# A change to a kernel

A Trainium2 kernel in raw Bass. Each change is traced through the code before it is run; then its result is given, and at the end why.

## The inputs

From the reference program:

~~~python
kernel_name = 'mk_hybrid_d2_jaxref_r8_c460b9'
~~~

The reference program's inputs, by name, type and shape:

~~~text
L0_attn_a_x: float32 [1, 2048, 256]
L0_attn_a_Wq: float32 [256, 256]
L0_attn_a_Wk: float32 [256, 256]
L0_attn_a_Wv: float32 [256, 256]
L0_attn_a_Wo: float32 [256, 256]
L0_attn_b_Wq: float32 [256, 256]
L0_attn_b_Wk: float32 [256, 256]
L0_attn_b_Wv: float32 [256, 256]
L0_attn_b_Wo: float32 [256, 256]
L0_ffn_w_gate: float32 [1024, 256]
L0_ffn_w_up: float32 [1024, 256]
L0_ffn_w_down: float32 [256, 1024]
L1_attn_a_W_attn: float32 [256, 768]
L1_attn_a_W_proj: float32 [256, 256]
L1_attn_a_lambda_q1: float32 [256]
L1_attn_a_lambda_k1: float32 [256]
L1_attn_a_lambda_q2: float32 [256]
L1_attn_a_lambda_k2: float32 [256]
L1_attn_b_Wkv: float32 [256, 64]
L1_attn_b_Wkup: float32 [64, 256]
L1_attn_b_Wvup: float32 [64, 256]
L1_attn_b_Wq: float32 [256, 256]
L1_attn_b_Wqr: float32 [256, 64]
L1_attn_b_Wkr: float32 [64, 64]
L1_attn_b_Wo: float32 [256, 256]
L1_ffn_weight: float32 [256, 256]
L1_ffn_scale: float32 [256]
~~~

## The kernel

This version passes the check below. Parts that the changes do not touch are left out, as marked.

~~~python
from contextlib import ExitStack
import numpy as np
import concourse.bass as bass
from concourse import mybir
F32 = mybir.dt.float32
F32R = mybir.dt.float32r
BF16 = mybir.dt.bfloat16
I32 = mybir.dt.int32
ALU = mybir.AluOpType
ACT = mybir.ActivationFunctionType
AX = mybir.AxisListType
P = 128
T, D, HID = 2048, 256, 1024
H, DH = 16, 16
NB = T // P
CH = 512
NC = T // CH
BPC = CH // P
KD = D // P
HG = 4
NG = H // HG
NP = HG // 2
VW = DH + 1
HALF = 64
SROWS = 3 * DH
KROWS = SROWS + 2
ROPE = 64
LATENT = 64
LN_EPS = 1e-5
EPS = 1e-7
LOWEST = -3.0e38
LAMBDA_INIT = 0.2
DIFF_SCALE = (D // H // 2) ** -0.5
MAX_NORM = 0.99
LAG = 2
SETS = 3
PAIRS = 2
SLOTS = 3
AR_RING = 5
STACK_STEP = 5
SLACK = 9.0
class Count:
    def __init__(self, base=0):
        self.base, self.k = base, 0
    def next(self):
        self.k += 1
        return self.base + self.k
class Layer:
    def __init__(self, name, causal, zeros, rope, sem):
        self.name, self.causal, self.zeros, self.rope = name, causal, zeros, rope
        self.units, self.chunk_first, self.chunk_last = [], [], []
        for g in range(NG):
            for c in range(NC):
                self.chunk_first.append(len(self.units))
                for sb in range(BPC * (c + 1) if causal else NB):
                    self.units.append((g, c, sb, max(0, sb - BPC * c) * P if causal else 0))
                self.chunk_last.append(len(self.units) - 1)
        self.n_unit = len(self.units)
        self.n_group = self.n_unit // NG
        self.jobs = []
        for g in range(NG):
            for tb in range(NB):
                end = (tb + 1) * P if causal else T
                for i, s0 in enumerate(range(0, end, CH)):
                    w = min(CH, end - s0)
                    self.jobs += [(g, p, tb, i, s0, w, causal and s0 + w == end) for p in range(NP)]
        self.tiles = [(tb, i, s0, w) for g, p, tb, i, s0, w, _ in self.jobs if p == 0 and g == 0] if rope else []
        self.masked = [u for u in range(self.n_unit) if self.diagonal(u)]
        self.mask_no = {u: NP * n for n, u in enumerate(self.masked)}
        self.plan()
        s = lambda x: sem(f"{name}_{x}")
        self.stack_in = s("stack_in")
        self.ones_in = s("ones_in")
        self.max_rows_in = s("max_rows_in")
        self.rope_in = s("rope_in")
        self.slot_ready = s("slot_ready")
        self.slot_free = s("slot_free")
        self.neg_ready = s("neg_ready")
        self.rows_high = s("rows_high")
        self.shift_exp = s("shift_exp")
        self.rest_ready = s("rest_ready")
        self.rest_used = s("rest_used")
        self.score_ready = s("score_ready")
        self.exp_done = s("exp_done")
        self.mask_done = s("mask_done")
        self.pv_done = s("pv_done")
        self.out_saved = s("out_saved")
        self.out_read = s("out_read")
        self.chain = s("chain")
    def diagonal(self, u):
        _, c, sb, off = self.units[u]
        return self.causal and sb >= BPC * c
    def plan(self):
        width = lambda u: (CH - self.units[u][3]) / CH
        ones, done_at = [], []
        for n, (g, p, tb, i, s0, w, diag) in enumerate(self.jobs):
            ones.append(((1.24 if self.rope else 1.14) * w / CH + (0.34 if self.rope else 0.1), ("max", n)))
            if n + 1 == len(self.jobs) or self.jobs[n + 1][2] // BPC != tb // BPC:
                cell = g * NC + tb // BPC
                ones += [(0.35, ("neg", cell)), (0.8, ("mtr", cell))]
                done_at.append(sum(x[0] for x in ones))
        total = done_at[-1]
        twos, starts = [], []
        run = 0.0
        def two(cost, *step):
            nonlocal run
            twos.append((cost, step))
            run += cost
        for u in range(self.n_unit + LAG):
            if u in self.chunk_first:
                starts.append(run)
            if u < self.n_unit:
                for p in range(NP):
                    two((0.9 if self.rope else 0.3) * width(u) + 0.1, "score", u, p)
            if u >= LAG:
                two(1.05 * width(u - LAG) + 0.2, "pv", u - LAG)
        whole = run
        points = [(x, min(total, y + SLACK)) for x, y in zip(starts, done_at)] + [(whole, total)]
        hull = []
        for pt in points:
            while len(hull) > 1 and (hull[-1][1] - hull[-2][1]) * (pt[0] - hull[-2][0]) <= (pt[1] - hull[-2][1]) * (hull[-1][0] - hull[-2][0]):
                hull.pop()
            hull.append(pt)
        def target(x):
            for (x0, y0), (x1, y1) in zip(hull, hull[1:]):
                if x <= x1:
                    return y0 + (y1 - y0) * (x - x0) / (x1 - x0)
            return total
        steps, late, run, given, at = [], [], 0.0, 0.0, 0
        for cost, step in twos:
            while at < len(ones) and given < target(run + cost / 2):
                given += ones[at][0]
                steps.append(ones[at][1])
                at += 1
            if step[0] == "score" and step[1] in self.chunk_first and step[2] == 0:
                cell = self.chunk_first.index(step[1])
                while ("mtr", cell) in [x for _, x in ones[at:at + 200]]:
                    given += ones[at][0]
                    steps.append(ones[at][1])
                    at += 1
                if self.zeros:
                    if cell == 0:
                        steps.append(("rest",))
                    steps.append(("shift", cell))
            if late and late[0][0] <= run:
                steps.append(late.pop(0)[1])
            steps.append(step)
            run += cost
            if step[0] == "pv" and step[1] in self.chunk_last:
                assert not late
                cell = self.chunk_last.index(step[1])
                steps.append(("save", cell))
                late.append((run + 3.0, ("otr", cell)))
        steps += [x for _, x in ones[at:]]
        self.steps = steps + [x for _, x in late]
TAKES = {"max": 2, "mtr": 1, "otr": 1}
def build(nc, a, out):
    nc.disable_value_cache = True
    ctx = ExitStack()
    with ctx:
        def sb(name, shape, dt=F32):
            return ctx.enter_context(nc.sbuf_tensor(name, shape, dt))
        def sem(name):
            return ctx.enter_context(nc.semaphore(name))
        def sb_at(name, shape, dt, offset):
            return nc.alloc_sbuf_tensor_at(name, shape, dt, offset=offset)
        def next_offset():
            return (nc.sbuf_base + 31) // 32 * 32
        X = sb("X", [P, NB, D])
        HT = sb("HT", [P, NC, KD, CH])
        ON = HT[:].rearrange("p c k t -> p (c k t)").rearrange("p (b d) -> p b d", d=D)
        VO = sb("VO", [P, NB * H * VW + 2 * DH - VW])
        VALL = VO[:, 0:NB * H * VW].rearrange("p (b h d) -> p b h d", h=H, d=VW)
        VALUES = VALL[:, :, :, 0:DH]
        v_tile = lambda b, h: VO[:, (b * H + h) * VW:(b * H + h) * VW + 2 * DH]
        q_at = next_offset()
        QR = sb("QR", [P, 2 * NP * T], F32R)
        QF = sb_at("QF", [P, 2 * NP * T], F32, q_at)
        k_at = next_offset()
        KR = sb("KR", [P, 2 * NP * T], F32R)
        KF = sb_at("KF", [P, 2 * NP * T], F32, k_at)
        PF = sb("PF", [P, SETS * HG * CH])
        PT = PF[:].rearrange("p (u j t) -> p u j t", u=SETS, j=HG)
        wa_at = next_offset()
        WA = sb("WA", [P, 6144])
        RQ = sb_at("RQ", [P, 2, T], F32R, wa_at)
        wb_at = next_offset()
        WB = sb("WB", [P, 4096])
        RK = sb_at("RK", [P, 2, T], F32R, wb_at)
        WC = sb("WC", [P, 3072])
        MASK = sb("MASK", [P, CH], BF16)
        JUNK = sb("JUNK", [P, BPC * D], BF16)
        OS = sb("OS", [P, CH])
        IDF = sb("IDF", [P, P])
        IDP = sb("IDP", [P, 2, P], BF16)
        MKP = sb("MKP", [P, 2, P], BF16)
        ONE = sb("ONE", [P, 1])
        CNT = sb("CNT", [P, NB])
        CNTI = sb("CNTI", [P, NB], I32)
        ZLAST = sb("ZLAST", [P, 1])
        MP = sb("MP", [P, NC + 1, NC, 2 * NP * BPC])
        MX = sb("MX", [P, NC, 2 * NP * BPC])
        MRH = sb("MRH", [2 * NP * BPC, P], F32R)
        MRL = sb("MRL", [2 * NP * BPC, P], F32R)
        EM = sb("EM", [P, 2, BPC, HG])
        TV = sb("TV", [P, 2, BPC, HG, DH])
        TZ = sb("TZ", [P, 2, BPC, HG])
        RZ = sb("RZ", [P, BPC, HG])
        ST = sb("ST", [P, BPC, 6])
        MV = sb("MV", [P, BPC, 2])
        NW = sb("NW", [P, 8, BPC])
        LAM = sb("LAM", [P, 8])
        QSC = sb("QSC", [P, 1])
        SEL = sb("SEL", [P, 2])
        PS = ctx.enter_context(nc.psum_tensor("PS", [P, 8 * CH], F32))
        bank = lambda b, n=CH, o=0: PS[:, b * CH + o:b * CH + o + n]
        GT = QF[:, 0:4096].rearrange("p (m t) -> p m t", t=CH)
        LNH = QF[:, 4096:6144].rearrange("p (x b d) -> p x b d", x=2, d=D)
        OT = QF[:, 6144:8192].rearrange("p (x k t) -> p x k t", x=2, k=KD)
        TH = PF[:, 0:1024].rearrange("p (x t) -> p x t", x=2)
        TA = PF[:, 1024:2048].rearrange("p (x t) -> p x t", x=2)
        Y2 = PF[:, 2048:3072].rearrange("p (b d) -> p b d", d=D)
        CUM = PF[:, 2048:4096].rearrange("p (x k t) -> p x k t", x=2, k=KD)
        CKV = PF[0:LATENT, 3072:4096].rearrange("p (x t) -> p x t", x=2)
        VH = PF[:, 4096:5120].rearrange("p (k t) -> p k t", k=KD)
        VS = PF[:, 5120:6144].rearrange("p (x t) -> p x t", x=2)
        STG = PF[:, 4096:6144].rearrange("p (x i t) -> p x i t", x=2, i=2)
        FS = PF[:, 0:(NB - 1) * D].rearrange("p (b d) -> p b d", d=D)
        TRI = PF[:, (NB - 1) * D:(NB - 1) * D + P]
        ONES = PF[:, (NB - 1) * D + P:NB * D]
        VREST = [WC[:, BPC * D * c:BPC * D * (c + 1)].rearrange("p (b d) -> p b d", d=D) for c in range(NC - 1)]
        VREST.append(WB[:, 0:BPC * D].rearrange("p (b d) -> p b d", d=D))
        COS = KF[0:ROPE, 4096:4096 + T]
        SIN = KF[0:ROPE, 4096 + T:4096 + 2 * T]
        RA = WA[0:ROPE, 5120:6144].rearrange("p (x t) -> p x t", x=2)
        WGT = WA[:, 0:2048].rearrange("p (k m) -> p k m", k=KD)
        WUT = WA[:, 2048:4096].rearrange("p (k m) -> p k m", k=KD)
        WDT = WA[:, 4096:6144].rearrange("p (m d) -> p m d", d=D)
        sq = lambda w, o: w[:, o:o + KD * D].rearrange("p (k n) -> p k n", k=KD)
        W0 = {x: sq(WB, 512 * i) for i, x in enumerate(("q", "k", "v", "o"))}
        WL = {x: sq(WB, 2048 + 512 * i) for i, x in enumerate(("q", "k", "v", "o"))}
        WAT = WB[:, 0:1536].rearrange("p (k n) -> p k n", k=KD)
        W1A = {"q": sq(WB, 1536), "k": sq(WB, 2048), "v": WAT[:, :, 2 * D:3 * D], "o": sq(WA, 4096)}
        W2 = {"q": sq(WC, 0), "o": sq(WC, 512)}
        WN = sq(WC, 1024)
        SCALE = WC[:, 1536:1792]
        WKV = WC[:, 1792:1920].rearrange("p (k n) -> p k n", k=KD)
        WQR = [WC[:, 1920 + 128 * i:2048 + 128 * i].rearrange("p (k n) -> p k n", k=KD) for i in range(2)]
        WKR = [WC[0:LATENT, 2176 + 64 * i:2240 + 64 * i] for i in range(2)]
        WKUP = WC[0:LATENT, 2304:2560]
        WVUP = WC[0:LATENT, 2560:2816]
        AR = [WA[:, 4096 + CH * n:4096 + CH * (n + 1)] for n in range(4)] + [WC[:, 1792:2304]]
        ARS = [HT[:, c].rearrange("p k t -> p (k t)") for c in range(NC)]
        NAT = {"gate": QF[:, 0:2048].rearrange("p (m d) -> p m d", d=D),
               "up": QF[:, 2048:4096].rearrange("p (m d) -> p m d", d=D),
               "down": QF[:, 6144:8192].rearrange("p (r m) -> p r m", r=KD)}
        NATL = {x: PF[:, 2048 + 512 * i:2048 + 512 * (i + 1)].rearrange("p (e d) -> p e d", e=KD) for i, x in enumerate(("q", "k", "v", "o"))}
        LV = WC[:, 2048:3072].rearrange("p (i d) -> p i d", d=D)
        L0 = Layer("a", True, True, False, sem)
        L1 = Layer("b", False, False, False, sem)
        L2 = Layer("c", True, False, True, sem)
        scr = {(L.name, w): nc.dram_tensor(f"parts_{L.name}_{w}", (2, D, T), F32, kind="Internal").ap()
               for L in (L0, L1, L2) for w in "qk"}
        scr_ar = nc.dram_tensor("rope_scores", (NB, P, T), F32, kind="Internal").ap()
        scr_r = {w: nc.dram_tensor(f"rope_parts_{w}", (2, ROPE, T), F32, kind="Internal").ap() for w in "qk"}
# ... lines 266 to 297 left out
        def each(*kinds):
            return [(k, c) for k in kinds for c in range(NC)]
        def wave(*kinds):
            return [(kinds[i], c) for t in range(2 * len(kinds) + NC) for i in range(len(kinds)) for c in [t - 2 * i] if 0 <= c < NC]
# ... lines 302 to 304 left out
        PROGRAM = [("in", start), ("A", None), ("", wave("o0", "ffn", "lin", "ffn") + each("p1")), ("B", None),
                   ("", wave("o1", "hyp", "p2") + each("ar")), ("C", None), ("", wave("o2", "hypout"))]
        HAS_NORM = {"in", "o0", "ffn", "lin", "o1", "hyp", "o2"}
        OUTW = {"o0": W0["o"], "o1": W1A["o"], "o2": W2["o"], "lin": WL["o"]}
        PROJ = {"p0": (L0, W0, T ** -0.5), "p1": (L1, W1A, None), "p2": (L2, W2, (DH + ROPE) ** -0.5)}
        N_TRANSPOSED = 16
        BANKS = {"in": (0, 0), "wt": (0, N_TRANSPOSED), "rest": (0, NB // 2), "p0": (4, 2), "p1": (4, 2), "p2": (8, 3), "o0": (2, 2), "o1": (2, 2), "o2": (2, 2),
                 "ffn": (18, 0), "lin": (6, 2), "hyp": (2, 0), "hypout": (2, 0)}
        ar_banks = lambda c: (BPC * (c + 1), 0)
        D_COUNT, A_COUNT, HT_AT = {}, {}, []
        NORM_OF = {}
        d_total, a_total = 0, 0
        for kind, steps in PROGRAM:
# ... lines 318 to 321 left out
            for i, (k, c) in enumerate(steps):
                steps[i] = (k, c, d_total, a_total)
                d_banks, a_banks = ar_banks(c) if k == "ar" else BANKS[k]
                d_total += d_banks
                a_total += a_banks
# ... lines 327 to 340 left out
        L_KEY = {"a": "A", "b": "B", "c": "C"}
        block = ctx.enter_context(nc.Block())
        STACK_DMAS = 16 * 12
        ROW_DMAS = 16 * 8
        ROPE_DMAS = 16 * 8
        PARTS_ORDER = [("q", 0), ("q", 1), ("k", 0), ("k", 1)]
        N_CONST = 9
        ROPE_PARTS = ((0, 0), (0, 1), (1, 0))
        passed = {n: sem(f"passed_{n}") for n in ("sp", "pool", "dve")}
        def settled(name, engine):
            engine.sem_inc(passed[name], 1)
        @block.sync
        def _(sp):
# ... lines 354 to 369 left out
            def project(kind, c, d0):
                L = PROJ[kind][0]
                t = slice(c * CH, (c + 1) * CH)
                tiles = [(scr[L.name, w][:, e * P:(e + 1) * P, t], P) for w, e in PARTS_ORDER]
                if L.rope:
                    tiles += [(scr_r[w][:, :, t], ROPE) for w in "qk"]
                for i, (dst, rows) in enumerate(tiles):
                    if i == 0 and c > 0:
                        parts_in_dram(L, c - 1)
                    n = parts.next() - 1
                    if rows == P:
                        sp.wait_ge(d_free, d0 + i + 1)
                    else:
                        sp.wait_ge(rope_split, rope_parts.next())
                    sp.dma_start(dst.rearrange("i f t -> f i t"), STG[0:rows, n % 2, :, :]).then_inc(parts_out[n % 2], 16)
# ... lines 385 to 387 left out
                    if c > 0:
                        load_chunk(L, c - 1, range(3 * i // len(tiles), 3 * (i + 1) // len(tiles)))
                        if L.rope and i < 4:
                            load_rope(L, c - 1, range(i, i + 1))
                parts_at[L.name, c] = parts.k
            def load_stacks(L, group, parity, t=slice(0, T), pieces=range(3)):
                for n in pieces:
                    for dst, w, i in ((QR, "q", (0, 0, 1)[n]), (KR, "k", (0, 1, 0)[n])):
                        x = scr[L.name, w][i, bass.ds(group * (HG * DH), HG * DH), t].rearrange("(q h d) t -> h d q t", q=NP, h=2)
                        for h in range(2):
                            rows = slice(HALF * h + n * DH, HALF * h + (n + 1) * DH)
                            y = dst[rows, bass.ds(parity * (NP * T), NP * T)].bitcast(F32)
                            sp.dma_start(y.rearrange("d (q t) -> d q t", q=NP)[:, :, t], x[h]).then_inc(L.stack_in, 16)
            def parts_in_dram(L, c):
                for i in range(2):
                    sp.wait_ge(parts_out[i], 16 * ((parts_at[L.name, c] + 1 - i) // 2))
            def load_chunk(L, c, pieces=range(3)):
                if c > 0 and len(pieces) and pieces[0] == 0:
                    sp.wait_ge(L.stack_in, c * STACK_DMAS)
                load_stacks(L, 0, 0, slice(c * CH, (c + 1) * CH), pieces)
            def max_rows(L, parity, c, ring):
                sp.wait_ge(L.slot_free, ring)
                settled("sp", sp)
                for i, src in enumerate((MRH, MRL)):
                    for x in range(2 * NP):
                        h, q = x // NP, x % NP
                        row = HALF * h + SROWS + i
                        dst = QR[row:row + 1, bass.ds(parity * (NP * T) + (q * T + c * CH), CH)].bitcast(F32)
                        sp.dma_start(dst.rearrange("o (b t) -> o b t", t=P), src[x * BPC:(x + 1) * BPC, :].bitcast(F32))\
                            .then_inc(L.max_rows_in, 16)
            def ar_load(L, n):
                tb, i, s0, w = L.tiles[n % len(L.tiles)]
                sp.dma_start(AR[n % AR_RING][:, 0:w], scr_ar[tb, :, s0:s0 + w]).then_inc(ar_in[n % AR_RING], 16)
            def attention_steps(L):
# ... lines 422 to 427 left out
                for step in L.steps:
# ... lines 429 to 439 left out
                    if step[0] == "pv" and step[1] in stacks:
                        g, i = stacks[step[1]]
                        if i == 0:
                            sp.wait_ge(L.pv_done, (g - 1) * L.n_group)
                            sp.wait_ge(L.stack_in, (g - 1 + NC) * STACK_DMAS)
                            settled("sp", sp)
                        load_stacks(L, g, g & 1, pieces=range(i, i + 1))
            def load_rope(L, c, pieces=range(4)):
                if c > 0 and pieces[0] == 0:
                    sp.wait_ge(L.rope_in, c * ROPE_DMAS)
                t = slice(c * CH, (c + 1) * CH)
                for n in pieces:
                    dst, w, i = ((RQ, "q", 0), (RK, "k", 0), (RQ, "q", 1), (RK, "k", 1))[n]
                    for h in range(2):
                        sp.dma_start(dst[HALF * h:HALF * (h + 1), i, t].bitcast(F32), scr_r[w][i, :, t]).then_inc(L.rope_in, 16)
            def rope_tiles(L, c, d0):
                if c == 0:
                    parts_in_dram(L, NC - 1)
                    load_rope(L, NC - 1)
                for n, (tb, i, s0, w) in enumerate(L.tiles):
                    if tb // BPC == c:
                        d0 += 1
                        sp.wait_ge(d_free, d0)
                        sp.dma_start(scr_ar[tb, :, s0:s0 + w], ARS[ar_place[n]][:, 0:w]).then_inc(ar_out[ar_place[n]], 16)
            def attention(L):
# ... lines 465 to 470 left out
                if L.rope:
                    half = NP * T
                    sp.dma_start(KR[SROWS:KROWS, half:2 * half].bitcast(F32), KR[SROWS:KROWS, 0:half].bitcast(F32)).then_inc(L.ones_in, 16)
                    for i in range(NC):
                        sp.wait_ge(ar_out[i], 16 * ar_place.count(i))
# ... lines 476 to 480 left out
            for kind, steps in PROGRAM:
                if steps is None:
                    attention(att[kind])
                    if kind == "A":
                        sp.wait_ge(L0.pv_done, L0.n_unit)
                        for dst, src in ((W2["q"], km(a["L1b_q"])), (W2["o"], km(a["L1b_o"])), (WN, km(a["hyp_w"])),
                                         (SCALE, a["hyp_scale"].partition_broadcast(P)),
# ... lines 488 to 498 left out
                for k, c, d0, a0 in steps:
# ... lines 500 to 502 left out
                    if (k, c) == ("p2", 0):
                        sp.wait_ge(L1.pv_done, L1.n_unit)
                        sp.dma_start(COS, a["cos"]).then_inc(rope_tab_in, 16)
                        sp.dma_start(SIN, a["sin"]).then_inc(rope_tab_in, 16)
# ... lines 507 to 516 left out
        def _(pool):
            g_ = nc.gpsimd
            order = Count()
            def link(ins):
                ins.then_inc(gp, 1)
                pool.wait_ge(gp, order.next())
            consts = Count()
            def constant(ins):
                ins.then_inc(const_ready, 1)
                pool.wait_ge(const_ready, consts.next())
# ... lines 527 to 532 left out
            for rows in (slice(0, HALF), slice(HALF, P)):
                link(g_.memset(IDP[rows], 0.0))
                ins = g_.affine_select(out=IDP[rows], in_=IDP[rows], compare_op=ALU.not_equal, fill=1.0, base=0,
                                       pattern=[[HALF, 2], [-1, P]], channel_multiplier=1)
                link(ins) if rows.start == 0 else constant(ins)
                link(g_.memset(MKP[rows], 0.0))
                ins = g_.affine_select(out=MKP[rows], in_=MKP[rows], compare_op=ALU.is_ge, fill=LOWEST, base=0,
                                       pattern=[[HALF, 2], [-1, P]], channel_multiplier=1)
                link(ins) if rows.start == 0 else constant(ins)
            constant(g_.memset(ONE[:], 1.0))
            constant(g_.memset(VO[:], 1.0))
# ... lines 544 to 550 left out
            def suffixes():
                pool.wait_ge(a_free, rest_a0)
                link(g_.memset(TRI, 1.0))
                link(g_.affine_select(out=TRI, in_=TRI, compare_op=ALU.is_gt, fill=0.0, base=0,
                                      pattern=[[-1, P]], channel_multiplier=1))
                link(g_.memset(ONES, 1.0))
                sums = FS.rearrange("p b (h d) -> p b h d", d=DH)
                g_.tensor_copy(sums[:, NB - 2], VALUES[:, NB - 1]).then_inc(fs_ready, 1)
                for n, b in enumerate(range(NB - 3, -1, -1)):
                    pool.wait_ge(fs_ready, n + 1)
                    g_.tensor_tensor(sums[:, b], sums[:, b + 1], VALUES[:, b + 1], ALU.add).then_inc(fs_ready, 1)
            def attention_steps(L):
                for step in L.steps:
                    if step[0] == "shift":
# ... lines 565 to 568 left out
                        settled("pool", pool)
                        rest = VREST[c][:, :, g * HG * DH:(g + 1) * HG * DH].rearrange("p b (j d) -> p b j d", d=DH)
                        g_.tensor_tensor(TV[:, c % 2], rest, EM[:, c % 2].unsqueeze(3).to_broadcast([P, BPC, HG, DH]), ALU.mult)\
                            .then_inc(L.rest_ready, 1)
                        count = CNT[:, BPC * c:BPC * (c + 1)].unsqueeze(2).to_broadcast([P, BPC, HG])
                        g_.tensor_tensor(TZ[:, c % 2], EM[:, c % 2], count, ALU.mult).then_inc(L.rest_ready, 1)
                    if step[0] == "score" and L.diagonal(step[1]):
                        _, u, q = step
                        off = L.units[u][3]
                        tile = PT[:, u % SETS, 2 * q:2 * q + 2, off:off + P]
                        pool.wait_ge(L.exp_done, NP * u + q + 1)
                        settled("pool", pool)
                        g_.affine_select(out=tile, in_=tile, compare_op=ALU.is_ge, fill=0.0, base=0,
                                         pattern=[[0, 2], [1, P]], channel_multiplier=-1).then_inc(L.mask_done, 1)
            for kind, steps in PROGRAM:
                if steps is None:
                    L = att[kind]
# ... lines 586 to 591 left out
                for k, c, d0, a0 in steps:
                    if (k, c) == ("p1", 0):
                        pool.wait_ge(w1_in, 16)
                        half = D // 2
                        for n, w in enumerate(("q", "k")):
                            for i in range(2):
                                dst = W1A[w].rearrange("p k (h i d) -> p k h i d", i=2, d=DH // 2)[:, :, :, i, :]
                                o = (2 * i + n) * half
                                src = WAT[:, :, o:o + half].rearrange("p k (h d) -> p k h d", d=DH // 2)
                                for kk in range(KD):
                                    g_.tensor_copy(dst[:, kk], src[:, kk]).then_inc(perm_done, 1)
        @block.tensor
        def _(pe):
            mm = nc.tensor.matmul
            nd, na = Count(), Count()
            def d_bank():
                n = nd.next() - 1
                if n >= 4:
                    pe.wait_ge(d_free, n - 3)
                return n % 4
            def a_bank():
                n = na.next() - 1
                if n >= 4:
                    pe.wait_ge(a_free, n - 3)
                return 4 + n % 4
            def over_k(dst, left, right, n=KD):
                for k in range(n):
                    ins = mm(dst, left(k), right(k), start=k == 0, stop=k == n - 1)
                return ins
            def rope_product(dst, h, left, l0, m, right, r0, n, r, start=True):
                rows = slice(HALF * h, HALF * (h + 1))
                i, k = ROPE_PARTS[r]
                return mm(dst, left[rows, i, l0:l0 + m], right[rows, k, r0:r0 + n], start=start and r == 0, stop=r == len(ROPE_PARTS) - 1)
            def weight_transposes():
                pe.wait_ge(w_nat_in, 16 * 7)
# ... lines 627 to 643 left out
            def norm_transposes(n):
                pe.wait_ge(norm_ready, n + 1)
                for k in range(KD):
                    b = a_bank()
                    for i in range(BPC):
                        ins = nc.tensor.transpose(bank(b, P, i * P), LNH[:, n % 2, i, k * P:(k + 1) * P], IDF[:])
                    ins.then_inc(a_ready, 1)
            def token_major(left, right, n_k, ring, ready, wide=2):
                for h in range(BPC // 2):
                    b = ring()
                    for i in range(2):
                        ins = over_k(bank(b, D, i * D), lambda k: left(k, 2 * h + i), right, n_k)
                    ins.then_inc(ready, 1)
            def main(k, c, d0, a0):
# ... lines 658 to 666 left out
                if k in ("p0", "p1"):
                    L, W, _ = PROJ[k]
# ... lines 669 to 676 left out
                if k == "p2":
                    L, W, _ = PROJ[k]
# ... lines 679 to 685 left out
                    for e in range(KD):
                        b = d_bank()
                        mm(bank(b), WKUP[:, e * P:(e + 1) * P], CKV[:, c % 2, :], start=True, stop=True).then_inc(d_ready, 1)
                    for i in range(2):
                        b = d_bank()
                        over_k(bank(b)[0:ROPE], lambda kk: WQR[i][:, kk, :], ht).then_inc(d_ready, 1)
                    for i in range(2):
                        b = d_bank()
                        mm(bank(b)[0:ROPE], WKR[i], CKV[:, c % 2, :], start=True, stop=True).then_inc(d_ready, 1)
                    token_major(lambda kk, i: CKV[:, c % 2, blk(i)], lambda kk: WVUP, 1, a_bank, a_ready)
                if k in ("o0", "o1", "o2"):
# ... lines 697 to 703 left out
                if k == "ffn":
# ... lines 705 to 708 left out
                    for h in range(BPC // 2):
                        b = d_bank()
                        for i in range(2):
                            for m in range(HID // P):
                                if h == 0 and i == 0:
                                    pe.wait_ge(d_free, d0 + 2 * m + 2)
                                ins = mm(bank(b, D, i * D), GT[:, m, blk(2 * h + i)], WDT[:, m, :], start=m == 0, stop=m == HID // P - 1)
                        ins.then_inc(d_ready, 1)
                if k == "lin":
                    for e in range(KD):
                        for w in ("v", "k", "q"):
                            b, ready = (a_bank(), a_ready) if w == "v" else (d_bank(), d_ready)
                            over_k(bank(b), lambda kk: WL[w][:, kk, e * P:(e + 1) * P], ht).then_inc(ready, 1)
                    pe.wait_ge(d_free, d0 + 2 * KD)
# ... lines 723 to 733 left out
            def rest_products():
                for n in range(NB // 2):
                    x = a_bank()
                    for i in range(2):
                        b = 2 * n + i
                        dst = bank(x, D, i * D)
                        if b < NB - 1:
                            pe.wait_ge(fs_ready, NB - 1 - b)
                            mm(dst, ONES, FS[:, b], start=True, stop=False)
                        ins = mm(dst, TRI, VALUES[:, b], start=b == NB - 1, stop=True)
                    ins.then_inc(a_ready, 1)
            def max_pair(L, n, slots):
                g, p, tb, i, s0, w, diag = L.jobs[n]
                masked = diag and not L.rope
                t0 = (g % 2 * NP + p) * T
                for h in range(2):
                    rows = slice(HALF * h, HALF * h + SROWS)
                    if slots[h][1]:
                        pe.wait_ge(L.slot_free, slots[h][1])
                    ins = mm(bank(slots[h][0], w), QR[rows, t0 + tb * P:t0 + (tb + 1) * P], KR[rows, t0 + s0:t0 + s0 + w],
                             start=True, stop=not masked)
                    if not masked:
                        ins.then_inc(L.slot_ready, 1)
                if masked:
                    for r in range(2):
                        for h in range(2):
                            rows = slice(HALF * h, HALF * (h + 1))
                            ins = mm(bank(slots[h][0], P, w - P), IDP[rows, r, :], MKP[rows, r, :], start=False, stop=r == 1)
                            if r == 1:
                                ins.then_inc(L.slot_ready, 1)
            def attention(L):
                pe.wait_ge(d_free, D_COUNT[L_KEY[L.name]])
                pe.wait_ge(a_free, rest_a0 if L.zeros else A_COUNT[L_KEY[L.name]])
                pe.wait_ge(const_ready, N_CONST)
                ring = Count()
                for step in L.steps:
                    if step[0] in TAKES:
                        slots = []
                        for _ in range(TAKES[step[0]]):
                            n = ring.next()
                            slots.append(((n - 1) % SLOTS, n - SLOTS if n > SLOTS else None))
                        slot = slots[0][0]
                        if step[0] != "max" and slots[0][1]:
                            pe.wait_ge(L.slot_free, slots[0][1])
                    if step[0] == "rest":
                        rest_products()
                    if step[0] == "max":
                        job = step[1]
                        g, _, tb, i = L.jobs[job][:4]
                        if g > 0 and tb == 0 and i == 0 and L.jobs[job][1] == 0:
                            pe.wait_ge(L.stack_in, (NC + g) * STACK_DMAS)
                        if g == 0 and tb % BPC == 0 and i == 0 and L.jobs[job][1] == 0:
                            pe.wait_ge(L.stack_in, (tb // BPC + 1 if L.causal else NC) * STACK_DMAS)
                        max_pair(L, job, slots)
                    if step[0] == "mtr":
                        pe.wait_ge(L.neg_ready, step[1] + 1)
                        nc.tensor.transpose(bank(slot, P)[0:2 * NP * BPC], MX[:, step[1] % NC, :], IDF[:]).then_inc(L.slot_ready, 1)
                    if step[0] == "otr":
                        pe.wait_ge(L.out_saved, step[1] + 1)
                        for i in range(BPC):
                            ins = nc.tensor.transpose(bank(slot, P, i * P), OS[:, i * P:(i + 1) * P], IDF[:])
                        ins.then_inc(L.slot_ready, 1)
                    if step[0] == "score":
                        _, u, q = step
                        g, c, sb_, off = L.units[u]
                        t0 = (g % 2 * NP + q) * T
                        if u in L.chunk_first and q == 0:
                            pe.wait_ge(L.max_rows_in, (g * NC + c + 1) * ROW_DMAS)
                        if L.zeros and (u, q) == (0, 0):
                            pe.wait_ge(a_free, A_COUNT["A"])
                        if L.rope and (u, q) == (L.n_group, 0):
                            pe.wait_ge(L.ones_in, 16)
                        n = NP * u + q
                        if n >= PAIRS:
                            pe.wait_ge(L.exp_done, n - PAIRS + 1)
                        dst = [bank(SLOTS + 2 * (n % PAIRS) + h, CH - off) for h in range(2)]
                        for h in range(2):
                            rows = slice(HALF * h, HALF * h + KROWS)
                            ins = mm(dst[h], KR[rows, t0 + sb_ * P:t0 + (sb_ + 1) * P], QR[rows, t0 + c * CH + off:t0 + (c + 1) * CH],
                                     start=True, stop=not L.rope)
                            if not L.rope:
                                ins.then_inc(L.score_ready, 1)
                        if L.rope:
                            for r in range(len(ROPE_PARTS)):
                                for h in range(2):
                                    ins = rope_product(dst[h], h, RK, sb_ * P, P, RQ, c * CH + off, CH - off, r, start=False)
                                    if r == len(ROPE_PARTS) - 1:
                                        ins.then_inc(L.score_ready, 1)
                    if step[0] == "pv":
                        u = step[1]
                        g, c, sb_, off = L.units[u]
                        first, last = u in L.chunk_first, u in L.chunk_last
                        if first and u > 0:
                            pe.wait_ge(L.out_saved, g * NC + c)
                        if L.diagonal(u):
                            pe.wait_ge(L.mask_done, L.mask_no[u] + NP)
                        else:
                            pe.wait_ge(L.exp_done, NP * (u + 1))
                        for j in range(HG):
                            ins = mm(PS[32 * j:32 * j + 2 * DH, 7 * CH + off:8 * CH], v_tile(sb_, HG * g + j), PT[:, u % SETS, j, off:CH],
                                     start=first, stop=last, tile_position=(0, 32 * j), skip_group_check=True)
                        ins.then_inc(L.pv_done, 1)
                pe.wait_ge(L.slot_free, ring.k)
                pe.wait_ge(L.out_saved, NG * NC)
            pe.wait_ge(const_ready, 1)
            norms = Count()
            norm_of = {}
            for kind, steps in PROGRAM:
                if steps is None:
                    attention(att[kind])
                    continue
                pending = None
                if kind == "" and steps[0][0] == "o1":
                    pe.wait_ge(w2_in, 16 * 15)
                    pe.wait_ge(wo1_in, 16)
                for k, c, d0, a0 in steps:
                    if k != "in":
                        main(k, c, d0, a0)
                    if pending is not None:
                        norm_transposes(pending)
                    pending = norms.next() - 1 if k in HAS_NORM else None
                    if pending is not None:
                        norm_of[c] = pending
                assert pending is None
            assert (nd.k, na.k) == (d_total, a_total)
        @block.scalar
        def _(act):
            sc = nc.scalar
            na, nd = Count(), Count()
            c_tanh, c_v, c_n2 = Count(), Count(), Count()
            def take(dst, src_of, scale=1.0, rows=P):
                n = na.next() - 1
                act.wait_ge(a_ready, n + 1)
                src = src_of(4 + n % 4)
                if scale == 1.0:
                    return sc.copy(dst, src)
                return sc.mul(dst, src, scale)
            def weight_copies():
                for w in (WGT, WUT):
                    for k in range(KD):
                        for m in range(2):
                            take(w[:, k, m * CH:(m + 1) * CH], bank).then_inc(a_free, 1)
                for m in range(4):
                    take(WDT[:, 2 * m:2 * m + 2, :], lambda b: bank(b).rearrange("p (m d) -> p m d", d=D)).then_inc(a_free, 1)
                for w in ("q", "k", "v", "o"):
                    take(WL[w], lambda b: bank(b).rearrange("p (k e) -> p k e", k=KD)).then_inc(a_free, 1)
            def main(k, c, d0, a0):
# ... lines 881 to 888 left out
                if k in ("o0", "o1", "o2"):
                    for kk in range(KD):
                        take(OT[:, c % 2, kk, :], bank, 1.0 - LAMBDA_INIT if k == "o1" else 1.0).then_inc(a_free, 1)
                if k == "p2":
                    take(CKV[:, c % 2, :], lambda b: bank(b)[0:LATENT]).then_inc(a_free, 1)
# ... lines 894 to 899 left out
                if k in ("p0", "p1", "p2"):
                    L, W, scale = PROJ[k]
                    for i, (w, e) in enumerate(PARTS_ORDER):
                        if (w, scale, c, e) == ("q", None, 0, 0):
                            act.wait_ge(lam_done, 1)
                        factor = 1.0 if w == "k" else QSC[:] if scale is None else float(scale)
                        n = parts.next() - 1
                        if n >= 2:
                            act.wait_ge(parts_out[n % 2], 16 * (n // 2))
                        act.wait_ge(d_ready, d0 + i + 1)
                        sc.activation(STG[:, n % 2, 0, :].bitcast(F32R), bank((d0 + i) % 4), ACT.Copy, scale=factor).then_inc(high_ready, 1)
                    if L.rope:
                        for _ in "qk":
                            n = parts.next() - 1
# ... lines 914 to 918 left out
                    for h in range(2):
                        b0 = BPC * c + 2 * h
                        take(VALUES[:, b0:b0 + 2].rearrange("p b h d -> p (b h) d"),
                             lambda b: bank(b).rearrange("p (x d) -> p x d", d=DH)).then_inc(a_free, 1)
                if k == "ffn":
                    for m in range(HID // P):
# ... lines 925 to 934 left out
            def norm_copies(c):
                for k in range(KD):
                    take(HT[:, c, k, :], bank).then_inc(a_free, 1)
            gates = []
            for kind, steps in PROGRAM:
                if steps is None:
                    L = att[kind]
                    act.sem_inc(L.out_read, 1)
                    for step in L.steps:
                        if step[0] == "shift":
# ... lines 945 to 949 left out
                            sc.activation(shift, MX[:, c, :].rearrange("p (h q b) -> p h q b", h=2, q=NP), ACT.Exp, scale=-1.0)\
                                .then_inc(L.shift_exp, 1)
                        if step[0] == "score":
                            _, u, q = step
                            off = L.units[u][3]
                            n = NP * u + q
                            act.wait_ge(L.score_ready, 2 * (n + 1))
                            if q == 0 and u >= SETS:
                                act.wait_ge(L.pv_done, u - SETS + 1)
                            b = SLOTS + 2 * (n % PAIRS)
                            src = PS[:, b * CH:(b + 2) * CH].rearrange("p (h t) -> p h t", h=2)[:, :, 0:CH - off]
                            sc.activation(PT[:, u % SETS, 2 * q:2 * q + 2, off:CH], src, ACT.Exp).then_inc(L.exp_done, 1)
                        if step[0] == "save":
                            cell = step[1]
                            act.wait_ge(L.pv_done, L.chunk_last[cell] + 1)
                            act.wait_ge(L.out_read, cell + 1)
                            sc.copy(OS[:], bank(7)).then_inc(L.out_saved, 1)
                    continue
                pending = None
                for k, c, d0, a0 in steps:
                    main(k, c, d0, a0)
                    if pending is not None:
                        norm_copies(pending)
                    pending = c if k in HAS_NORM else None
        @block.vector
        def _(dve):
# ... lines 976 to 979 left out
            def link(*ins):
                for i in ins:
                    i.then_inc(vc, 1)
                    order.k += 1
                dve.wait_ge(vc, order.k)
            def bank_in():
                n = nd.next() - 1
                dve.wait_ge(d_ready, n + 1)
                return n % 4
            def rsqrt(dst, src, tmp):
                link(v.tensor_scalar(dst.bitcast(I32), src.bitcast(I32), 1, None, ALU.logical_shift_right))
                link(v.tensor_scalar(dst.bitcast(I32), dst.bitcast(I32), -1.0, float(0x5F3759DF), ALU.mult, ALU.add))
                for _ in range(3):
                    link(v.scalar_tensor_tensor(out=tmp, in0=dst, scalar=-0.5, in1=src, op0=ALU.mult, op1=ALU.mult))
                    link(v.tensor_tensor(tmp, tmp, dst, ALU.mult))
                    link(v.scalar_tensor_tensor(out=dst, in0=tmp, scalar=1.5, in1=dst, op0=ALU.add, op1=ALU.mult))
            norms = Count()
            def norm(c):
                n = norms.next() - 1
                link(*[v.bn_stats(ST[:, i, :], X[:, BPC * c + i, :]) for i in range(BPC)])
                link(*[v.bn_aggr(MV[:, i, :], ST[:, i, :]) for i in range(BPC)])
                link(v.tensor_scalar(NW[:, 0, :], MV[:, :, 1], LN_EPS, None, ALU.add))
                rsqrt(NW[:, 1, :], NW[:, 0, :], NW[:, 2, :])
                if n >= 2:
                    dve.wait_ge(a_free, HT_AT[n - 2])
                for i in range(BPC):
                    ins = v.tensor_scalar(LNH[:, n % 2, i, :], X[:, BPC * c + i, :], MV[:, i, 0:1], NW[:, 1, i:i + 1],
                                          ALU.subtract, ALU.mult)
                ins.then_inc(norm_ready, 1)
            def residual(c):
                for h in range(2):
                    b = bank_in()
                    x = X[:, BPC * c + 2 * h:BPC * c + 2 * h + 2, :]
                    ins = v.tensor_tensor(x, bank(b).rearrange("p (b d) -> p b d", d=D), x, ALU.add)
                    ins.then_inc(d_free, 1)
                    order_x(ins)
            def order_x(ins):
                dve.wait_ge(d_free, nd.k)
            def low_part(rows, n, src, factor):
                dve.wait_ge(high_ready, n + 1)
                return v.scalar_tensor_tensor(out=STG[0:rows, n % 2, 1, :].bitcast(F32R), in0=src, scalar=factor,
                                              in1=STG[0:rows, n % 2, 0, :], op0=ALU.mult, op1=ALU.subtract)
            def main(k, c, d0, a0):
                if k in PROJ:
                    L, W, scale = PROJ[k]
                    for w, e in PARTS_ORDER:
                        b = bank_in()
                        factor = 1.0 if w == "k" else QSC[:] if scale is None else float(scale)
                        low_part(P, c_parts.next() - 1, bank(b), factor).then_inc(d_free, 1)
                    if L.rope:
                        if c == 0:
                            dve.wait_ge(rope_tab_in, 32)
                        t = slice(c * CH, (c + 1) * CH)
                        for w in "qk":
                            s = float(scale) if w == "q" else 1.0
                            n = c_parts.next() - 1
                            for i, tab in enumerate((COS, SIN)):
# ... lines 1037 to 1059 left out
                if k == "lin":
                    for e in range(KD):
# ... lines 1062 to 1065 left out
                        dve.wait_ge(d_free, nd.k)
                        init = 0.0 if c == 0 else CUM[:, (c + 1) % 2, e, CH - 1:CH]
                        ins = v.tensor_tensor_scan(CUM[:, c % 2, e, :], ONE[:].to_broadcast([P, CH]), TA[:, n % 2, :], init,
                                                   ALU.mult, ALU.add)
# ... lines 1070 to 1078 left out
                if k == "ar":
                    for n, (tb, i, s0, w) in enumerate(L2.tiles):
# ... lines 1081 to 1087 left out
                        if s0 + w == (tb + 1) * P:
                            ins = v.tensor_tensor(dst, src, MASK[:, CH - w:CH], ALU.add)
                        else:
                            ins = v.tensor_copy(dst, src)
                        ins.then_inc(d_free, 1)
                if k in ("hyp", "hypout"):
# ... lines 1094 to 1103 left out
                    link(v.tensor_tensor(NW[:, 3, :], NW[:, 0, :], NW[:, 1, :], ALU.mult))
                    v.tensor_scalar(NW[:, 4, :], NW[:, 3, :], EPS, None, ALU.max).then_inc(n2_ready, 1)
                    dve.wait_ge(n2_ready, c_n2.next())
                    link(v.tensor_scalar(NW[:, 6, :], NW[:, 4, :], EPS, None, ALU.add))
# ... lines 1108 to 1110 left out
                    link(v.tensor_tensor(NW[:, 7, :], NW[:, 3, :], NW[:, 6, :], ALU.mult))
                    link(v.tensor_scalar(NW[:, 7, :], NW[:, 7, :], EPS, None, ALU.max))
                    link(v.reciprocal(NW[:, 7, :], NW[:, 7, :]))
                    link(v.tensor_scalar(NW[:, 7, :], NW[:, 7, :], MAX_NORM, 1.0, ALU.mult, ALU.min))
# ... lines 1115 to 1120 left out
                    if k == "hypout":
                        done[-1].then_inc(x_done, 1)
                        dve.wait_ge(x_done, c + 1)
                    else:
                        link(*done)
            def attention_steps(L):
                ring, chain = Count(), Count()
                def clink(ins):
                    ins.then_inc(L.chain, 1)
                    dve.wait_ge(L.chain, chain.next())
                for step in L.steps:
# ... lines 1132 to 1171 left out
                    if step[0] == "otr":
# ... lines 1173 to 1178 left out
                        if L.zeros:
                            dve.wait_ge(L.rest_ready, 4 + 2 * (cell + 1))
                            dve.wait_ge(L.rest_used, 2 + cell)
                            v.tensor_tensor(RZ[:], src[:, :, :, DH], TZ[:, c % 2], ALU.add).then_inc(L.out_read, 1)
                            dve.wait_ge(L.out_read, cell + 2)
                            clink(v.reciprocal(RZ[:], RZ[:]))
                            v.tensor_tensor(TV[:, c % 2], src[:, :, :, 0:DH], TV[:, c % 2], ALU.add).then_inc(L.slot_free, 1)
                            dve.wait_ge(L.slot_free, n)
                            v.tensor_tensor(dst, TV[:, c % 2], RZ[:].unsqueeze(3).to_broadcast([P, BPC, HG, DH]), ALU.mult)\
                                .then_inc(L.rest_used, 1)
                        else:
                            dve.wait_ge(L.slot_free, n - 1)
                            v.reciprocal(RZ[:], src[:, :, :, DH]).then_inc(L.out_read, 1)
                            dve.wait_ge(L.out_read, cell + 2)
                            v.tensor_tensor(dst, src[:, :, :, 0:DH], RZ[:].unsqueeze(3).to_broadcast([P, BPC, HG, DH]), ALU.mult)\
                                .then_inc(L.slot_free, 1)
            def lambdas():
                dve.wait_ge(lam_in, 16 * 5)
                link(*[v.tensor_tensor_reduce(out=JUNK[:, i * D:(i + 1) * D], in0=LV[:, 2 * i, :], in1=LV[:, 2 * i + 1, :], scale=1.0, scalar=0.0,
                                              op0=ALU.mult, op1=ALU.add, accum_out=LAM[:, i:i + 1]) for i in range(2)])
                v.tensor_copy(LAM[:, 4:6], LAM[:, 0:2]).then_inc(lam_dots, 1)
                dve.wait_ge(lam_exp, 1)
                link(v.tensor_tensor(LAM[:, 6:7], LAM[:, 2:3], LAM[:, 3:4], ALU.subtract))
                link(v.tensor_scalar(LAM[:, 6:7], LAM[:, 6:7], LAMBDA_INIT, -DIFF_SCALE, ALU.add, ALU.mult))
                link(v.tensor_scalar(LAM[:, 7:8], SEL[:, 0:1], DIFF_SCALE, None, ALU.mult))
                v.scalar_tensor_tensor(out=QSC[:], in0=SEL[:, 1:2], scalar=LAM[:, 6:7], in1=LAM[:, 7:8], op0=ALU.mult,
                                       op1=ALU.add).then_inc(lam_done, 1)
            def attention(L):
                link(v.memset(MP[:], LOWEST))
                if L.zeros:
                    link(v.memset(MP[:, NC], 0.0))
                    link(v.tensor_copy(MP[:, NC, NC - 1, BPC - 1::BPC], ZLAST[:].to_broadcast([P, 2 * NP])))
                if L.rope:
                    dve.wait_ge(a_free, A_COUNT[L_KEY[L.name]])
                    for i in range(NC):
                        dve.wait_ge(ar_out[i], 16 * ar_place.count(i))
                attention_steps(L)
# ... lines 1216 to 1230 left out
_NAMES = {"x": "L0_attn_a_x", "L0a_q": "L0_attn_a_Wq", "L0a_k": "L0_attn_a_Wk", "L0a_v": "L0_attn_a_Wv", "L0a_o": "L0_attn_a_Wo",
# ... lines 1232 to 1237 left out
def _shape_constants():
    inv = (1.0 / np.power(np.float32(10000.0), np.arange(0, ROPE, 2, dtype=np.float32) / np.float32(ROPE))).astype(np.float32)
    angle = np.outer(inv, np.arange(T, dtype=np.float32)).astype(np.float32)
    cos, sin = np.cos(angle).astype(np.float32), np.sin(angle).astype(np.float32)
    first = (np.arange(P) % DH < DH // 2).astype(np.float32)
    return {"cos": np.concatenate([cos, cos]), "sin": np.concatenate([-sin, sin]), "rows": np.stack([first, 1 - first], 1)}
def kernel(**inputs):
    import concourse.bacc as bacc
    from concourse.bass_utils import run_bass_kernel_spmd
    nc = bacc.Bacc("TRN2", target_bir_lowering=False, num_devices=1)
    given = {k: np.ascontiguousarray(inputs[n]) for k, n in _NAMES.items()}
    given.update(_shape_constants())
    arrays = {f"in_{k}": np.ascontiguousarray(x) for k, x in given.items()}
    aps = {k: nc.dram_tensor(f"in_{k}", x.shape, mybir.dt.from_np(x.dtype), kind="ExternalInput").ap() for k, x in given.items()}
    out = nc.dram_tensor("out_0", (1, T, D), F32, kind="ExternalOutput").ap()
    build(nc, aps, out)
    return run_bass_kernel_spmd(nc, [arrays], core_ids=[0]).results[0]["out_0"]
~~~

## The check

Each version is built for the chip and then run in the instruction-level simulator with its race detector on. The run must end, and the outputs must be finite and agree with the reference within bounds. A version can fail by a data race, a semaphore race, a deadlock, NaN or inf, wrong values, a read of memory that it has not written, or a refusal by the build. The simulator fills memory that was never written with NaN and refuses most reads of bytes that still belong to an earlier tile.

## Change 1, to the kernel above

~~~diff
--- before.py
+++ after.py
@@ -109,11 +109,16 @@
         for u in range(self.n_unit + LAG):
             if u in self.chunk_first:
                 starts.append(run)
+            k = u - LAG
+            part = max(0.0, width(k) - 0.5) if k >= 0 else 0.0
             if u < self.n_unit:
-                for p in range(NP):
-                    two((0.9 if self.rope else 0.3) * width(u) + 0.1, "score", u, p)
-            if u >= LAG:
-                two(1.05 * width(u - LAG) + 0.2, "pv", u - LAG)
+                two((0.9 if self.rope else 0.3) * width(u) + 0.1, "score", u, 0)
+            if part:
+                two(1.05 * part + 0.1, "half", k)
+            if u < self.n_unit:
+                two((0.9 if self.rope else 0.3) * width(u) + 0.1, "score", u, 1)
+            if k >= 0:
+                two(1.05 * (width(k) - part) + 0.1, "pv", k)
         whole = run
         points = [(x, min(total, y + SLACK)) for x, y in zip(starts, done_at)] + [(whole, total)]
         hull = []
@@ -819,9 +824,13 @@
                                     ins = rope_product(dst[h], h, RK, sb_ * P, P, RQ, c * CH + off, CH - off, r, start=False)
                                     if r == len(ROPE_PARTS) - 1:
                                         ins.then_inc(L.score_ready, 1)
-                    if step[0] == "pv":
+                    if step[0] in ("half", "pv"):
                         u = step[1]
                         g, c, sb_, off = L.units[u]
+                        if step[0] == "half":
+                            end = CH // 2
+                        else:
+                            off, end = max(off, CH // 2), CH
                         first, last = u in L.chunk_first, u in L.chunk_last
                         if first and u > 0:
                             pe.wait_ge(L.out_saved, g * NC + c)
@@ -830,9 +839,10 @@
                         else:
                             pe.wait_ge(L.exp_done, NP * (u + 1))
                         for j in range(HG):
-                            ins = mm(PS[32 * j:32 * j + 2 * DH, 7 * CH + off:8 * CH], v_tile(sb_, HG * g + j), PT[:, u % SETS, j, off:CH],
+                            ins = mm(PS[32 * j:32 * j + 2 * DH, 7 * CH + off:7 * CH + end], v_tile(sb_, HG * g + j), PT[:, u % SETS, j, off:end],
                                      start=first, stop=last, tile_position=(0, 32 * j), skip_group_check=True)
-                        ins.then_inc(L.pv_done, 1)
+                        if step[0] == "pv":
+                            ins.then_inc(L.pv_done, 1)
                 pe.wait_ge(L.slot_free, ring.k)
                 pe.wait_ge(L.out_saved, NG * NC)
             pe.wait_ge(const_ready, 1)
~~~

### Trace

1. The hunks in order.
 - Planner in `Layer.plan`: for each loop trip `u`, with `k = u - LAG`, the order becomes score (u,0), optional `"half"` of k, score (u,1), `"pv"` of k. `part = max(0.0, width(k) - 0.5)` decides whether a half exists. This affects only the step list and its costs.
 - Tensor engine, `if step[0] in ("half", "pv")`: the column range becomes `off..256` for a half and `max(off,256)..512` for a pv. It touches PSUM bank 7 and PT, and the waits `out_saved`, `mask_done`, `exp_done`.
 - The matmul gets `end` in its output and moving slices, with `start=first, stop=last` unchanged. `pv_done` is incremented only by a `"pv"` step.

2. Planner indices. For u = 0 and 1, k is -2 and -1. The conditional `if k >= 0 else 0.0` keeps `width(k)` from being called, so part is 0 and neither half nor pv is emitted. At u = 2, k = 0. At the tail, u = n_unit and n_unit+1 skip both scores, and k = n_unit-2 and n_unit-1 get their pv. Every unit therefore gets exactly one pv, and `pv_done` still reaches n_unit.

3. Column ranges. Possible offsets are 0, 128, 256, 384.
 - off 0: width 1, part 0.5; half is 0..256, pv is 256..512.
 - off 128: width 0.75, part 0.25; half is 128..256, pv is 256..512.
 - off 256: part 0, no half; pv is 256..512.
 - off 384: part 0, no half; pv is 384..512.
 The ranges are never empty and together they cover exactly the old `off..CH`. The output stays inside bank 7 (7*512 to 8*512), and PT is sliced to the same width. Operand shapes agree and the engine and memories are the same as before.

4. Does the new `"half"` kind confuse another engine? The printed consumers test names: scalar tests `"shift"`, `"score"`, `"save"`; gpsimd tests `"shift"`, `"score"`; the tensor engine tests its own list, and `TAKES` has no `"half"`. Parts of the sync and vector `attention_steps` are left out and are not guessed at. In the planner, `save` is appended only after `"pv"` of a `chunk_last` unit, so a half never triggers it.

5. Can the planner's `assert not late` fire? A causal c = 0 chunk has four units. Its pv costs, halves included, are 1.05 * 2.5 plus 0.1 for each of six pieces, about 3.2. Its scores in layer a cost 2 * (0.3 * 2.5 + 0.4) = 2.3. About 5.5 of run passes between two saves even there, against the 3.0 delay of an `otr`. Larger chunks and the rope layer cost more. The pending `otr` is popped before the next save, so the assertion holds.

6. Can the new order deadlock? Take u = 5, k = 3. Score (5,0) has n = 10 and waits `exp_done` 9. The half of 3 waits `exp_done` 8; in the causal layers unit 3 has no half, and its pv waits the mask of unit 3. Score (5,1) has n = 11 and waits `exp_done` 10, which exp (4,1) supplies. Exp (5,0) waits `pv_done` 3, meaning units 0 to 2, and pv 2 is issued in trip u = 4. No wait points forward. For the first unit of a chunk, the half waits `out_saved` g*NC+c, and the previous chunk's `save` comes earlier in the same step list, after that chunk's last pv. That closes.

7. Are the half's accesses ordered against the other engines? It reads PT set u % 3, which is overwritten only after `act.wait_ge(L.pv_done, u - SETS + 1)`. That increment comes from the last matmul of the later pv. The Trainium skill's TensorE page states that matmuls start and complete in program order, so the half has finished by then. The same ordering covers `sc.copy(OS[:], bank(7))`, which waits on `pv_done` of the chunk's last unit. The half's first write after a save is behind `out_saved`. No race arises here.

8. `start=first` now appears on two matmuls of one unit, in the same bank and the same quadrant. Does the second disturb the first? For each j the output is partitions 32j..32j+32, one full quadrant, of bank 7. The Trainium skill's PSUM page says `first_mm` clears the written bits over the whole 2 KiB bank on the quadrants written, whichever columns the matmul names, and leaves the data. A later matmul without it adds where the bit is set and overwrites where it is clear.

9. Trip by hand, layer b (not causal), g = 0, c = 0, quadrant j = 0.
 - Half of unit 0, start=True: clears the bank's bits, writes columns 0..255 with unit 0's product, sets those bits.
 - Pv of unit 0, start=True: clears the bits of all 512 columns, writes 256..511, sets only 256..511. Columns 0..255 hold data with bits clear.
 - Half of unit 1, start=False: the bits of 0..255 are clear, so it overwrites. Unit 0's contribution is gone.
 - Pv of unit 1: 256..511 have bits set, so it adds correctly.
 - Units 2 to 15 add normally to both ranges.
 At the save, columns 0..255 hold units 1..15 only, for numerator and denominator alike, since the ones column of `v_tile` travels in the same matmul. Keys 0..127 are dropped for half of the queries of every chunk.

10. Causal layers. For c = 0, unit 1 has off 128, so its half overwrites 128..255 only. Columns 0..127 keep unit 0's data, which is all they need. Queries 128..255 lose keys 0..127, typically more than half of their keys. For c ≥ 1, units 0 and 1 both have off 0, so all of columns 0..255 lose the first key block. The damage recurs in every group and chunk.

11. Could this be NaN instead? Every damaged column still receives positive exponentials from a later unit: queries 128..255 of chunk 0 keep their diagonal block. The denominator stays finite and nonzero, and layer a adds its rest terms. The results are finite. `skip_group_check=True` asks to skip the group check, so no refusal is apparent for the second start.

12. Weighing. Ranges, waits and planner bookkeeping close. The second `start=first` in one bank and quadrant erases the written bits of the first half on every schedule, because both matmuls sit on one in-order queue. Attention is then renormalised over a set of keys missing 128 entries for half the queries, in all three layers, which is far beyond rounding. The forecast is a run that ends with finite but wrong values.

Verdict before the run: it gives wrong values (chance of passing: 3 in 100).

### Result

The version produced NaN or inf.

~~~text
NonfiniteError: RZ has 1280 nonfinite elements, 3.90625%
~~~

## Trying a fix

Step 9 found the fault. The 1280 elements are 3.90625% of 32768, the size of `RZ` broadcast over `DH`: 80 distinct reciprocals. Where the dropped key block held every exponential that had not underflowed, the denominator likely became zero, so step 11's finiteness argument fails.

~~~diff
--- before.py
+++ after.py
@@ -841,5 +841,5 @@
                         for j in range(HG):
                             ins = mm(PS[32 * j:32 * j + 2 * DH, 7 * CH + off:7 * CH + end], v_tile(sb_, HG * g + j), PT[:, u % SETS, j, off:end],
-                                     start=first, stop=last, tile_position=(0, 32 * j), skip_group_check=True)
+                                     start=first and step[0] == "half", stop=last, tile_position=(0, 32 * j), skip_group_check=True)
                         if step[0] == "pv":
                             ins.then_inc(L.pv_done, 1)
~~~

Every chunk's first unit has offset 0, so its half always exists and clears the whole bank once per quadrant. Its pv then finds the bits of columns 256 to 511 clear and overwrites them; the next half adds to 0 to 255. No wait or count changes. The remaining risk is a fault in the left-out vector or sync code that the nonfinite values hid, which seems small. Chance of passing: 91 in 100.

The patched version passed the check.

The run confirms that one start per chunk and quadrant removes the fault; the patched version was not run on a chip. It does not show that the 80 reciprocals came from underflow. The forecast's "the next half adds to 0 to 255" is too wide for chunk 0 of a causal layer: unit 1 has `off` 128 and adds to 128 to 255. The patch cures the fault, adds no wait and keeps the split.

## Why change 1 failed

The deciding rule is on the Trainium skill's PSUM page: a start clears the written bits of the whole bank on its quadrants, and a later matmul without one overwrites where the bit is clear. Before the change one matmul per unit and quadrant covered all 512 columns of a chunk's first unit, so its single start preceded every sum. By that page a chip would lose the same sums; whether it would show inf there is not run.

The trace in hindsight. Steps 8 to 10 found the cause; step 11 got the symptom wrong, and step 12 repeats it. Step 12's "for half the queries, in all three layers" is also too wide: in chunk 0 of layers a and c only queries 128 to 255 lose a key block, as step 10 says. Step 11 said "The denominator stays finite and nonzero" because every damaged column "still receives positive exponentials".

That assumed an fp32 exponential cannot underflow to 0. It never compared the shift with the keys left. The max jobs cover all visible keys, `max_rows` puts `MRH` and `MRL` into the score operand, and the double start does not touch these; the vector lines that should make `MRH` and `MRL` from the maxima are left out. A query whose maximum lies in the dropped block can therefore keep only terms near zero. The non-`zeros` branch, `v.reciprocal(RZ[:], src[:, :, :, DH])`, has no guard; only layer a adds `TZ`.

The printed lines showed that inf was possible. They did not show that the scores are spread widely enough.

To carry over. When accumulations on different columns of one bank and quadrant are open at once, at most the first matmul issued there may carry `start`. A piece that has already received all its terms keeps its data under a later start. If the lost terms feed a softmax denominator, check whether the remaining shifted exponentials can be zero before forecasting finite wrong values.
